# A change to a kernel

A Trainium2 kernel in raw Bass. Each change is traced through the code before it is run; then its result is given, and at the end why.

## The inputs

From the reference program:

~~~python
kernel_name = 'mk_adj_resnorm_d2_adj_r2_d1f286'
~~~

The reference program's inputs, by name, type and shape:

~~~text
x: float32 [128, 64, 256]
adj: bool [128, 64, 64]
L0_gnn_Wq: float32 [256, 256]
L0_gnn_bq: float32 [256]
L0_gnn_Wk: float32 [256, 256]
L0_gnn_bk: float32 [256]
L0_gnn_Wv: float32 [256, 256]
L0_gnn_bv: float32 [256]
L0_gnn_Wo: float32 [256, 256]
L0_gnn_bo: float32 [256]
L1_gnn_W: float32 [4, 256, 256]
L1_gnn_bW: float32 [4, 256]
L1_gnn_attn: float32 [4, 256, 256]
L1_gnn_A_w: float32 [256, 1024]
L1_gnn_fc_w: float32 [256, 256]
L1_gnn_g1_w: float32 [256, 256]
L1_gnn_g2_w: float32 [256, 256]
L1_gnn_gbias: float32 [256]
~~~

## The kernel

This version passes the check below. Parts that the changes do not touch are left out, as marked.

~~~python
import numpy as np
import concourse.bass as bass
from concourse import mybir
from contextlib import ExitStack
F32 = mybir.dt.float32
F32R = mybir.dt.float32r
BF16 = mybir.dt.bfloat16
U8 = mybir.dt.uint8
ACT = mybir.ActivationFunctionType
ALU = mybir.AluOpType
AX = mybir.AxisListType
GRAPHS, S, D = 128, 64, 256
P = 128
HEADS, HD = 8, 32
H2 = 4
NG = 8
NP = NG // 2
TOK = NG * S
GROUPS = GRAPHS // NG
DC = D // P
JB = HEADS // 2
KC = H2 * DC
SCALE = float(1.0 / np.sqrt(HD))
NEG = 1.0e9
EPS = 1e-5
BANKS = 4
# ... lines 27 to 34 stand in the diff
          "hf1": 1,
          "cat0": 2, "cat1": 3, "cat2": 0, "cat3": 1, "cat4": 2, "cat5": 3, "cat6": 0, "cat7": 1,
          "ha0": 2, "ha1": 3, "z0": 0, "z1": 1, "R0": 0, "R1": 1}
BANK_OF = {"A": A_BANK, "B": B_BANK}
U_TILES = [(q2, c, b) for q2 in range(2) for c in range(DC) for b in range(2)]
def stage_kernel(nc, x, xT, adjS, adjT, masks, eye, wq, bq, wk, bk, wv, bv, wo, bo,
                 Wn, attn, AwT, fcn, g1T, g2T, gb, out):
    ctx = ExitStack()
    with ctx:
        def sem(name):
            return ctx.enter_context(nc.semaphore(name))
        place = [0]
        def at(name, shape, dt, offset):
            return nc.alloc_sbuf_tensor_at(name, shape, dt, offset=offset)
# ... lines 49 to 54 left out
        def region(nbytes):
            off = base + place[0]
            place[0] += (nbytes + 31) // 32 * 32
            return off
        def sb(name, shape, dt=F32):
            return at(name, shape, dt, region(size(shape, dt)))
        def pair(name, shape):
            return sb(name + "_hi", shape, F32R), sb(name + "_lo", shape, F32R)
        Wq, Wk, Wv, Wo = (pair(n, [P, DC, D]) for n in ("wq", "wk", "wv", "wo"))
        Wt = pair("wt", [P, DC, H2 * D])
        G = pair("g", [P, DC, H2 * D])
        FF = pair("ff", [P, DC, 2 * D])
        Aw = pair("aw", [P, KC, D])
        G2 = pair("g2", [P, DC, D])
        bias_q, bias_k, bias_v = (sb(n, [P, DC]) for n in ("bias_q", "bias_k", "bias_v"))
        bo_all = sb("bo_all", [P, D])
        ident = sb("ident", [P, P])
        mask_static = sb("mask_static", [P, JB - 1, S], BF16)
        eye2 = sb("eye2", [P, S])
        half = sb("half", [P, NP])
        x_hi, x_lo = pair("x", [P, DC, TOK])
        r_q, r_S, r_PT = region(4096), region(8192), region(8192)
        qT = at("qT", [P, DC, TOK], F32, r_q)
        Abuf = at("Abuf", [P, NP, H2, S], F32, r_q)
        kT = sb("kT", [P, DC, TOK])
        probs = at("probs", [P, JB, TOK], F32, r_S)
# ... lines 81 to 90 stand in the diff
        T = at("T", [P, DC, H2, TOK], F32, r_cat)
        cat_hi = at("cat_hi", [P, KC, TOK], F32R, r_cat)
        cat_lo = at("cat_lo", [P, KC, TOK], F32R, r_cat + 16384)
        U_hi = at("U_hi", [P, DC, H2, TOK], F32R, r_U)
        U_lo = at("U_lo", [P, DC, H2, TOK], F32R, r_U + 16384)
        haT_hi = at("haT_hi", [P, DC, TOK], F32R, r_U)
        haT_lo = at("haT_lo", [P, DC, TOK], F32R, r_U + 4096)
        th = at("th", [P, DC, TOK], F32, r_U + 8192)
        res = at("res", [P, NP, D], F32, r_U + 12288)
# ... lines 100 to 106 stand in the diff
        stats1, stats2 = (sb(n, [P, NP, 6]) for n in ("stats1", "stats2"))
        mv1, mv2 = (sb(n, [P, NP, 2]) for n in ("mv1", "mv2"))
        rstd1, rstd2, var1, from1 = (sb(n, [P, NP]) for n in ("rstd1", "rstd2", "var1", "from1"))
        W_nat = at("W_nat", [P, DC * H2, D + 1], F32, r_cat)
        attn_nat = at("attn_nat", [P, DC, H2, D], F32, r_cat + 8256)
        M1 = at("M1", [P, DC, H2, D], F32, r_cat + 16448)
        fc_nat = at("fc_nat", [P, DC, D], F32, r_cat + 24640)
        g1_raw = at("g1_raw", [P, DC, D], F32, r_cat + 26688)
        ff_sum = at("ff_sum", [P, DC, D], F32, r_cat + 28736)
        gb_all = at("gb_all", [P, D], F32, r_cat + 30784)
        raw_q, raw_k, raw_v, raw_o = (at(n, [P, DC, D], F32, r_U + 2048 * i)
                                      for i, n in enumerate(("raw_q", "raw_k", "raw_v", "raw_o")))
        raw_A = at("raw_A", [P, KC, D], F32, r_U + 8192)
        raw_g2 = at("raw_g2", [P, DC, D], F32, r_U + 16384)
        raw_m = at("raw_m", [P, JB - 1, S], F32, r_U + 18432)
        w_sum = at("w_sum", [P, DC * H2], F32, r_U + 19200)
        w_off = at("w_off", [P, DC * H2], F32, r_U + 19232)
        fc_sum = at("fc_sum", [P, DC], F32, r_U + 19264)
# ... lines 125 to 128 left out
        fullA, takenA, fullB, takenB = ([sem(f"{n}{b}") for b in range(BANKS)]
# ... lines 130 to 132 left out
        early_in = [sem(f"early_in{n}") for n in range(4)]
        nat_in, attn_in, late_in, bias_in, mask_in, eye_in, ident_in, gate_in, rows_in = (
            sem(n) for n in ("nat_in", "attn_in", "late_in", "bias_in", "mask_in", "eye_in", "ident_in", "gate_in",
                             "rows_in"))
        xT_in, x_in, adjS_in, adjT_in, stored = (sem(n) for n in ("xT_in", "x_in", "adjS_in", "adjT_in", "stored"))
        early_hi, late_hi, weights_ready, late_ready, consts_ready = (
            sem(n) for n in ("early_hi", "late_hi", "weights_ready", "late_ready", "consts_ready"))
        sum_W, off_W, W_ready, sum_fc, fc_ready = (
            sem(n) for n in ("sum_W", "off_W", "W_ready", "sum_fc", "fc_ready"))
        set_full, set_read, set_hi, ff_hi, ff_ready = (
            sem(n) for n in ("set_full", "set_read", "set_hi", "ff_hi", "ff_ready"))
        x_hi_ready, x_ready, or_ready, mask_ready, xb_ready = (
            sem(n) for n in ("x_hi_ready", "x_ready", "or_ready", "mask_ready", "xb_ready"))
        max_ready, shifted, exp_ready, sum_ready, den_ready, probs_ready = (
            sem(n) for n in ("max_ready", "shifted", "exp_ready", "sum_ready", "den_ready", "probs_ready"))
# ... lines 148 to 153 stand in the diff
        e_ready, resT_ready, res_ready, stats2_ready, mv2_ready, root2, rstd2_ready, out_ready = (
            sem(n) for n in ("e_ready", "resT_ready", "res_ready", "stats2_ready", "mv2_ready", "root2",
                             "rstd2_ready", "out_ready"))
        passed = sem("passed")
        def carried(eng):
            eng.sem_inc(passed, 1)
# ... lines 160 to 163 left out
        def bank_of(which, name):
            return BANK[which][BANK_OF[which][name]]
# ... lines 166 to 170 left out
        def filled(ins, which, name):
            ins.then_inc(FULL[which][BANK_OF[which][name]], 1)
# ... lines 173 to 176 left out
        def take(ins, which, name):
            ins.then_inc(TAKEN[which][BANK_OF[which][name]], 1)
        def await_taken(eng, which, name, g):
            b, count = before(which, name, g)
            eng.wait_ge(TAKEN[which][b], count + 1)
# ... lines 182 to 190 left out
        def tile_cols(t, p):
            return t[:, p * P:p * P + P]
        def even_first(t):
            return t.rearrange("p (q b n) -> p b q n", q=NP, b=2)
# ... lines 195 to 200 left out
        def _(sp):
            def load(dst, src, s):
                sp.dma_start(dst, src).then_inc(s, 16)
            def xT_load(g):
                load(x_raw[:], xT[bass.ds(g, 1)].rearrange("o p c t -> (o p) c t"), xT_in)
            def adjS_load(g):
                for half_ in range(2):
                    load(adjS_u8[half_ * S:half_ * S + S], adjS[bass.ds(g, 1)].rearrange("o s b t -> (o s) b t"), adjS_in)
# ... lines 209 to 221 left out
            for half_ in range(2):
                load(eye2[half_ * S:half_ * S + S], eye[0:S, 0:S], eye_in)
            load(ident[:], eye, ident_in)
# ... lines 225 to 232 left out
            def adjT_load(g):
                if later(g):
                    sp.wait_ge(A_ready, g * 2)
                    carried(sp)
                load(adjT_u8[:], adjT[bass.ds(g, 1)].rearrange("o m p n -> (o m) p n"), adjT_in)
            def next_loads(g):
                for c in range(DC):
                    for b in range(2):
                        await_taken(sp, "A", f"attn{c}{b}", g - 1)
                carried(sp)
                xT_load(g)
                sp.wait_ge(or_ready, g)
# ... lines 245 to 251 stand in the diff
                sp.wait_ge(out_ready, g * NP + NP)
                carried(sp)
                sp.dma_start(out[bass.ds(g, 1)].rearrange("o p t d -> t (o p) d"), res[:]).then_inc(stored, 16)
            def turn(A, B, more):
                if B is not None:
                    adjT_load(B)
# ... lines 258 to 262 left out
            whole(sp, turn)
            store(GROUPS - 1)
            sp.wait_ge(stored, 16 * GROUPS)
        @block.tensor
        def _(pe):
# ... lines 268 to 271 left out
            def dense(out, terms, first=True, last=True):
                for n, (a, b, asel, bsel) in enumerate(terms):
                    ins = product(out, a, b, asel, bsel, first and n == 0, last and n == len(terms) - 1)
                return ins
# ... lines 276 to 279 left out
            def M1_products(ns):
# ... lines 281 to 283 left out
                for n in ns:
                    hh, pc = n // DC, n % DC
                    bank = set_bank(n)
                    for oc in range(DC):
                        ins = pe.matmul(bank[:, 0:D], attn_nat[:, oc, hh, pc * P:pc * P + P],
                                        W_nat[:, oc * H2 + hh, 0:D], start=oc == 0, stop=oc == DC - 1)
                    ins.then_inc(set_full, 1)
            def G_products(ns):
                if 0 in ns:
                    pe.wait_ge(set_read, H2 * DC)
                for n in ns:
                    hh, dc = n // DC, n % DC
                    bank = set_bank(8 + n)
                    for pc in range(DC):
                        ins = pe.matmul(bank[:, 0:D], M1[:, pc, hh, dc * P:dc * P + P],
                                        W_nat[:, pc * H2 + hh, 0:D], start=pc == 0, stop=pc == DC - 1)
                    ins.then_inc(set_full, 1)
            def W_transposed():
                for n in range(4):
                    dc, two = n // 2, n % 2
                    bank = set_bank(16 + n)
                    for i in range(4):
                        hh, oc = 2 * two + i // DC, i % DC
                        ins = pe.transpose(bank[:, i * P:i * P + P], W_nat[:, oc * H2 + hh, dc * P:dc * P + P], ident[:])
                    ins.then_inc(set_full, 1)
            def gate_weights():
# ... lines 310 to 312 left out
                for dc in range(DC):
                    for oc in range(DC):
                        ins = pe.transpose(bank[:, dc * D + oc * P:dc * D + oc * P + P],
                                           fc_nat[:, oc, dc * P:dc * P + P], ident[:])
                ins.then_inc(set_full, 1)
                bank = set_bank(21)
                for dc in range(DC):
                    for oc in range(DC):
                        ins = pe.matmul(bank[:, dc * D:dc * D + D], fc_nat[:, oc, dc * P:dc * P + P], g1_raw[:, oc, :],
                                        start=oc == 0, stop=oc == DC - 1)
                ins.then_inc(set_full, 1)
            def queries(g):
# ... lines 325 to 327 left out
                for c in range(DC):
                    bank = claim(pe, "A", f"q{c}", g)
                    filled(dense(bank[:], [
                        (Wq, (x_hi, x_lo), lambda t, k=k: t[:, k, c * P:c * P + P], lambda t, k=k: t[:, k, :])
                        for k in range(DC)]), "A", f"q{c}")
            def keys(g):
                if not later(g):
                    pe.wait_ge(weights_ready, 2)
                for c in range(DC):
                    bank = claim(pe, "A", f"k{c}", g)
                    filled(dense(bank[:], [
                        (Wk, (x_hi, x_lo), lambda t, k=k: t[:, k, c * P:c * P + P], lambda t, k=k: t[:, k, :])
                        for k in range(DC)]), "A", f"k{c}")
            def values(g, t2):
                if not later(g):
                    pe.wait_ge(weights_ready, 3)
                bank = claim(pe, "A", f"v{t2}", g)
                for q in range(2):
                    p = 2 * t2 + q
                    ins = dense(bank[:, q * D:q * D + D], [
                        ((x_hi, x_lo), Wv, lambda t, k=k: tile_cols(t[:, k, :], p), lambda t, k=k: t[:, k, :])
                        for k in range(DC)])
                filled(ins, "A", f"v{t2}")
            def scores(g, banks, graphs):
                if 0 in banks and 0 in graphs:
                    for n in ("q0", "q1", "k0", "k1"):
                        await_taken(pe, "A", n, g)
# ... lines 355 to 357 left out
                for b in graphs:
                    for c in range(DC):
                        for j in banks:
                            rows = slice(HD * j, HD * j + HD)
                            ins = pe.matmul(bank_of("A", f"score{j}")[c * S:c * S + S, b * S:b * S + S],
                                            qT[rows, c, b * S:b * S + S], kT[rows, c, b * S:b * S + S],
                                            start=True, stop=True)
                            if b == NG - 1 and c == DC - 1:
                                filled(ins, "A", f"score{j}")
            def probs_T(g, js):
                if not later(g) and 0 in js:
                    pe.wait_ge(ident_in, 16)
                for j in js:
                    pe.wait_ge(probs_ready, g * JB + (j + 1))
                    bank = claim(pe, "A", f"probT{j}", g)
                    for p in range(NP):
# ... lines 374 to 381 stand in the diff
                    carried(pe)
                    for p in range(NP):
                        for j in range(JB):
                            for b in range(2):
                                ins = pe.matmul(bank_of("A", f"attn{c}{b}")[HD * j:HD * j + HD, p * S:p * S + S],
                                                v[b * S:b * S + S, p, c * P + HD * j:c * P + HD * j + HD],
                                                PT[b * S:b * S + S, j, p, c * S:c * S + S], start=True, stop=True)
                                if p == NP - 1 and j == JB - 1:
                                    filled(ins, "A", f"attn{c}{b}")
            def project(g):
                if not later(g):
                    pe.wait_ge(weights_ready, 4)
                for c in range(DC):
                    for b in range(2):
                        await_taken(pe, "A", f"attn{c}{b}", g)
                for t2 in range(2):
                    bank = claim(pe, "A", f"y{t2}", g)
                    for q in range(2):
                        p = 2 * t2 + q
                        ins = dense(bank[:, q * D:q * D + D], [
                            ((at_hi, at_lo), Wo, lambda t, k=k: tile_cols(t[:, k, :], p), lambda t, k=k: t[:, k, :])
                            for k in range(DC)])
                    filled(ins, "A", f"y{t2}")
            def h_T(g):
                pe.wait_ge(h_ready, g * NP + NP)
# ... lines 407 to 413 stand in the diff
                    if not later(g):
                        pe.wait_ge(set_read, SETUP)
                    for c in range(DC):
                        await_taken(pe, "A", f"hT{c}", g)
                bank = claim(pe, "B", f"T{n}", g)
                filled(dense(bank[:], [
                    (G, (hT_hi, hT_lo), lambda t, k=k: t[:, k, n * P:n * P + P], lambda t, k=k: t[:, k, :])
                    for k in range(DC)]), "B", f"T{n}")
            def h_fc(g, c):
# ... lines 423 to 425 left out
                filled(dense(bank[:], [
                    (FF, (hT_hi, hT_lo), lambda t, k=k: t[:, k, c * P:c * P + P], lambda t, k=k: even_first(t[:, k, :]))
                    for k in range(DC)]), "B", f"hf{c}")
            def adj_scores(g):
                for n in range(KC - BANKS, KC):
                    await_taken(pe, "B", f"T{n}", g)
                pe.wait_ge(hT_ready, g + 1)
                for q2 in range(2):
                    bank = claim(pe, "B", f"adj{q2}", g)
                    for q in range(2):
                        for k in range(DC):
                            for b in range(2):
                                first = (2 * (2 * q2 + q) + b) * S
                                ins = pe.matmul(
                                    bank[b * S:b * S + S, q * D:q * D + D].rearrange("p (h n) -> p h n", h=H2),
                                    hT[:, k, first:first + S], T[:, k, :, first:first + S], start=k == 0, stop=k == DC - 1)
# ... lines 442 to 459 stand in the diff
                        await_taken(pe, "B", f"U{q2}{c}{b}", g)
                for n in ns:
                    bank = claim(pe, "B", f"cat{n}", g)
                    filled(dense(bank[:], [
                        (Wt, (U_hi, U_lo), lambda t, k=k: t[:, k, n * P:n * P + P], lambda t, k=k: t[:, k, n // DC, :])
                        for k in range(DC)]), "B", f"cat{n}")
            def h_a(g):
                if not later(g):
                    pe.wait_ge(late_ready, 2)
                for c in range(DC):
                    bank = claim(pe, "B", f"ha{c}", g)
                    for k in range(KC):
                        if c == 0:
                            await_taken(pe, "B", f"cat{k}", g)
                        ins = product(bank[:], Aw, (cat_hi, cat_lo), lambda t: t[:, k, c * P:c * P + P],
                                      lambda t: t[:, k, :], k == 0, k == KC - 1)
                    filled(ins, "B", f"ha{c}")
# ... lines 477 to 483 left out
            def gate_a(g):
                pe.wait_ge(haT_ready, g * DC + DC)
                for c in range(DC):
                    filled(dense(bank_of("B", f"z{c}")[:], [
                        (G2, (haT_hi, haT_lo), lambda t, k=k: t[:, k, c * P:c * P + P], lambda t, k=k: t[:, k, :])
                        for k in range(DC)], first=False), "B", f"z{c}")
            def res_T(g):
                pe.wait_ge(resT_ready, g * DC + DC)
                for q2 in range(2):
                    bank = claim(pe, "B", f"R{q2}", g)
                    for q in range(2):
                        for c in range(DC):
                            ins = pe.transpose(bank[:, q * D + c * P:q * D + c * P + P],
                                               tile_cols(rT[:, c, :], 2 * q2 + q), ident[:])
                    filled(ins, "B", f"R{q2}")
            def turn(A, B, more):
                if B is None:
                    queries(0)
                    keys(0)
                    M1_products(range(2))
                    for two in (0, 2):
# ... lines 505 to 514 stand in the diff
                    project(0)
                    W_transposed()
                    gate_weights()
                    queries(1)
                    h_T(0)
                    keys(1)
                    return
                for n in range(KC):
                    T_tile(B, n)
                    if A is not None and 0 <= n - SCORES_FROM < 4:
                        two, part = (n - SCORES_FROM) // 2 * 2, (n - SCORES_FROM) % 2 * (NG // 2)
# ... lines 526 to 538 stand in the diff
                heads_out(B, range(KC // 2))
                if A is not None:
                    project(A)
                heads_out(B, range(KC // 2, KC))
                h_a(B)
                gate_h(B)
                if A is not None:
# ... lines 546 to 553 left out
        def _(act):
            def x_split(g):
                act.wait_ge(xT_in, g * 16 + 16)
                act.activation(x_hi[:], x_raw[:], ACT.Copy).then_inc(x_hi_ready, 1)
            def early():
                for n, (w, raw) in enumerate(((Wq, raw_q), (Wk, raw_k), (Wv, raw_v))):
                    act.wait_ge(early_in[n], 16)
                    act.activation(w[0][:], raw[:], ACT.Copy).then_inc(early_hi, 1)
                    if n == 0:
                        x_split(0)
            def masks_in():
                act.wait_ge(mask_in, 16)
                act.activation(mask_static[:], raw_m[:], ACT.Copy).then_inc(consts_ready, 1)
            def out_weight():
                act.wait_ge(early_in[3], 16)
                act.activation(Wo[0][:], raw_o[:], ACT.Copy).then_inc(early_hi, 1)
            def late():
                act.wait_ge(late_in, 16 * 2)
                for w, raw in ((Aw, raw_A), (G2, raw_g2)):
                    act.activation(w[0][:], raw[:], ACT.Copy).then_inc(late_hi, 1)
            def M1_copies(ns):
                for n in ns:
                    act.wait_ge(set_full, n + 1)
                    act.activation(M1[:, n % DC, n // DC, :], bankB[n % BANKS][:, 0:D], ACT.Copy) \
                       .then_inc(set_read, 1)
            def G_high(ns):
                for n in ns:
                    hh, dc = n // DC, n % DC
                    act.wait_ge(set_full, 8 + n + 1)
                    act.activation(G[0][:, dc, hh * D:hh * D + D], bankB[n % BANKS][:, 0:D], ACT.Copy).then_inc(set_hi, 1)
            def W_high():
                for n in range(4):
                    dc, two = n // 2, n % 2
                    act.wait_ge(set_full, 16 + n + 1)
                    act.activation(Wt[0][:, dc, two * 2 * D:two * 2 * D + 2 * D], bankB[n][:], ACT.Copy).then_inc(set_hi, 1)
            def gate_high():
                act.wait_ge(set_full, 21)
                act.activation(FF[0][:, :, 0:D], pairs_of(bankB[0]), ACT.Copy).then_inc(set_hi, 1)
                act.wait_ge(set_read, SETUP)
                act.activation(FF[0][:, :, D:2 * D], ff_sum[:], ACT.Copy).then_inc(ff_hi, 1)
# ... lines 594 to 597 left out
                    bank = await_tile(act, "A", f"q{c}", g)
                    take(act.activation(qT[:, c, :], bank[:], ACT.Identity, bias=bias_q[:, c:c + 1]), "A", f"q{c}")
            def keys(g):
                for c in range(DC):
                    bank = await_tile(act, "A", f"k{c}", g)
                    take(act.activation(kT[:, c, :], bank[:], ACT.Identity, bias=bias_k[:, c:c + 1]), "A", f"k{c}")
            def values(g, t2):
                bank = await_tile(act, "A", f"v{t2}", g)
                take(act.activation(v[:, 2 * t2:2 * t2 + 2, :], pairs_of(bank), ACT.Copy), "A", f"v{t2}")
            def exps(g, j):
                act.wait_ge(shifted, g * JB + (j + 1))
                act.activation(probs[:, j, :], probs[:, j, :], ACT.Exp, scale=SCALE).then_inc(exp_ready, 1)
            def probs_T(g, js):
                for j in js:
                    bank = await_tile(act, "A", f"probT{j}", g)
                    take(act.activation(PT[:, j, :, :], bank[:].rearrange("p (q s) -> p q s", q=NP), ACT.Copy),
                         "A", f"probT{j}")
            def attention(g):
                for c in range(DC):
                    for b in range(2):
                        bank = await_tile(act, "A", f"attn{c}{b}", g)
                        act.activation(of_graph(at_hi, c, b), bank[:, 0:D].rearrange("p (q s) -> p q s", q=NP), ACT.Identity,
                                       bias=bias_v[:, c:c + 1]).then_inc(at_hi_ready, 1)
            def h_T(g):
                for c in range(DC):
                    bank = await_tile(act, "A", f"hT{c}", g)
                    act.activation(hT_hi[:, c, :], bank[:], ACT.Copy).then_inc(hT_hi_ready, 1)
            def T_out(g, n):
                bank = await_tile(act, "B", f"T{n}", g)
                take(act.activation(T[:, n % DC, n // DC, :], bank[:], ACT.Copy), "B", f"T{n}")
            def h_fc(g, c):
                bank = await_tile(act, "B", f"hf{c}", g)
# ... lines 630 to 639 stand in the diff
                    carried(act)
                for c in range(DC):
                    for b in range(2):
                        bank = await_tile(act, "B", f"U{q2}{c}{b}", g)
                        first = b * D + q2 * P
                        act.activation(U_hi[:, c, :, first:first + P], bank[:].rearrange("p (h t) -> p h t", h=H2),
                                       ACT.Copy).then_inc(U_hi_ready, 1)
            def cat_high(g, ns):
                for n in ns:
                    bank = await_tile(act, "B", f"cat{n}", g)
                    act.activation(cat_hi[:, n, :], bank[:], ACT.Relu).then_inc(cat_hi_ready, 1)
            def h_a(g):
                for c in range(DC):
                    bank = await_tile(act, "B", f"ha{c}", g)
                    act.activation(haT_hi[:, c, :], bank[:], ACT.Copy).then_inc(haT_hi_ready, 1)
            def gate(g):
                for c in range(DC):
                    bank = await_tile(act, "B", f"z{c}", g)
                    ins = act.activation(th[:, c, :], bank[:], ACT.Tanh, scale=0.5)
                    take(ins, "B", f"z{c}")
            def res_out(g):
                if later(g):
                    act.wait_ge(stored, g * 16)
                    carried(act)
                for q2 in range(2):
                    bank = await_tile(act, "B", f"R{q2}", g)
                    take(act.activation(res[:, 2 * q2:2 * q2 + 2, :], pairs_of(bank), ACT.Copy), "B", f"R{q2}")
            def turn(A, B, more):
                if B is None:
# ... lines 669 to 673 left out
                    exps(0, 0)
                    values(0, 0)
                    M1_copies(range(2, 3))
                    exps(0, 1)
                    M1_copies(range(3, 6))
                    exps(0, 2)
# ... lines 680 to 689 stand in the diff
                    late()
                    x_split(1)
                    W_high()
# ... lines 693 to 698 stand in the diff
                    T_out(B, n)
                    if A is not None and n in EXP_AFTER:
                        exps(A, EXP_AFTER.index(n))
                h_fc(B, 0)
# ... lines 703 to 715 stand in the diff
                cat_high(B, range(KC // 2))
# ... lines 717 to 722 stand in the diff
                gate(B)
                if more:
                    queries(A + 1)
                    keys(A + 1)
                res_out(B)
            whole(act, turn)
        @block.vector
        def _(dve):
            def low(out, bank, hi, bias=0.0, op=ALU.add):
                return dve.scalar_tensor_tensor(out=out, in0=bank, scalar=bias, in1=hi.bitcast(F32), op0=op,
                                                op1=ALU.subtract)
            def mask(g):
# ... lines 735 to 737 left out
                dve.tensor_tensor(adj_or[:], adjS_u8[:], eye2[:, 0:S].unsqueeze(1).to_broadcast([P, NG, S]),
                                  ALU.max).then_inc(or_ready, 1)
            def early_low(n, w, raw):
                dve.wait_ge(early_hi, n + 1)
                dve.tensor_tensor(w[1][:], raw[:], w[0][:].bitcast(F32), ALU.subtract).then_inc(weights_ready, 1)
            def early():
                early_low(0, Wq, raw_q)
                dve.wait_ge(x_hi_ready, 1)
                dve.tensor_tensor(x_lo[:], x_raw[:], x_hi[:].bitcast(F32), ALU.subtract).then_inc(x_ready, 1)
                early_low(1, Wk, raw_k)
            def shifted_weights():
# ... lines 749 to 751 left out
                dve.tensor_tensor(w_off[:], W_nat[:, :, D], w_sum[:], ALU.subtract).then_inc(off_W, 1)
                dve.wait_ge(off_W, 1)
                dve.scalar_tensor_tensor(out=W_nat[:, :, 0:D], in0=w_off[:].unsqueeze(2).to_broadcast([P, DC * H2, D]),
# ... lines 755 to 774 left out
            def gate_low():
# ... lines 776 to 784 left out
                dve.tensor_tensor(FF[1][:, :, D:2 * D], ff_sum[:], FF[0][:, :, D:2 * D].bitcast(F32), ALU.subtract) \
                   .then_inc(ff_ready, 1)
            def shift(g, j):
                bank = await_tile(dve, "A", f"score{j}", g)
                if j == 0 and not later(g):
                    dve.wait_ge(consts_ready, 2)
                if j == JB - 1:
                    dve.wait_ge(mask_ready, g + 1)
                m = adj_or[:] if j == JB - 1 else mask_static[:, j:j + 1, :].to_broadcast([P, NG, S])
                view = probs[:, j, :].rearrange("p (b t) -> p b t", b=NG)
                take(dve.tensor_tensor(view, bank[:].rearrange("p (b t) -> p b t", b=NG), m, ALU.add),
                     "A", f"score{j}")
                await_taken(dve, "A", f"score{j}", g)
                dve.tensor_reduce(mx[:, j, :], view, AX.X, ALU.max).then_inc(max_ready, 1)
                dve.wait_ge(max_ready, g * JB + (j + 1))
                dve.tensor_tensor(view, view, mx[:, j, :].unsqueeze(2).to_broadcast([P, NG, S]), ALU.subtract) \
                   .then_inc(shifted, 1)
            def total(g, j):
                dve.wait_ge(exp_ready, g * JB + (j + 1))
                dve.tensor_reduce(den[:, j, :], probs[:, j, :].rearrange("p (b t) -> p b t", b=NG), AX.X,
                                  ALU.add).then_inc(sum_ready, 1)
                dve.wait_ge(sum_ready, g * JB + (j + 1))
# ... lines 807 to 814 left out
                total(g, 2)
                total(g, 3)
            def masked(g):
                dve.wait_ge(adjT_in, g * 16 + 16)
                for q2 in range(2):
                    part = slice(2 * q2, 2 * q2 + 2)
# ... lines 821 to 827 stand in the diff
                    hi, lo = (t[:, c, :, first:first + P] for t in (U_hi, U_lo))
                    dve.wait_ge(U_hi_ready, g * len(U_TILES) + (n + 1))
                    take(low(lo, bank_of("B", f"U{q2}{c}{b}")[:].rearrange("p (h t) -> p h t", h=H2), hi),
                         "B", f"U{q2}{c}{b}")
            def attention(g):
                for c in range(DC):
                    for b in range(2):
                        bank = bank_of("A", f"attn{c}{b}")[:, 0:D].rearrange("p (q s) -> p q s", q=NP)
                        dve.wait_ge(at_hi_ready, g * 4 + (2 * c + b + 1))
                        take(low(of_graph(at_lo, c, b), bank, of_graph(at_hi, c, b), bias_v[:, c:c + 1]),
                             "A", f"attn{c}{b}")
            def cat_low(g, ns):
                for n in ns:
                    dve.wait_ge(cat_hi_ready, g * KC + (n + 1))
                    take(low(cat_lo[:, n, :], bank_of("B", f"cat{n}")[:], cat_hi[:, n, :], 0.0, ALU.max), "B", f"cat{n}")
            def moments(g, src, stats, mv, stats_sem, mv_sem):
                for p in range(NP):
                    dve.bn_stats(stats[:, p, :], src[:, p, :]).then_inc(stats_sem, 1)
                dve.wait_ge(stats_sem, g * NP + NP)
                carried(dve)
                for p in range(NP):
                    dve.bn_aggr(mv[:, p, :], stats[:, p, :]).then_inc(mv_sem, 1)
            def residual(g):
                dve.wait_ge(xb_ready, g + 1)
                for t2 in range(2):
                    bank = await_tile(dve, "A", f"y{t2}", g)
                    part = y[:, 2 * t2:2 * t2 + 2, :]
                    take(dve.tensor_tensor(part, pairs_of(bank), part, ALU.add), "A", f"y{t2}")
                for t2 in range(2):
                    await_taken(dve, "A", f"y{t2}", g)
                moments(g, y, stats1, mv1, stats1_ready, mv1_ready)
# ... lines 859 to 865 stand in the diff
                    dve.wait_ge(hT_hi_ready, g * DC + (c + 1))
                    take(low(hT_lo[:, c, :], bank_of("A", f"hT{c}")[:], hT_hi[:, c, :]), "A", f"hT{c}")
            def h_a(g, c):
                bank = bank_of("B", f"ha{c}")
                dve.wait_ge(haT_hi_ready, g * DC + (c + 1))
                low(haT_lo[:, c, :], bank[:], haT_hi[:, c, :]).then_inc(haT_ready, 1)
                await_taken(dve, "B", f"hf{c}", g)
                dve.tensor_tensor(hf[:, c, :], hf[:, c, :], bank[:], ALU.subtract)
                new = rT[:, c, :].rearrange("p (b q n) -> p b q n", b=2, q=NP)
                take(dve.tensor_tensor(new, even_first(hT[:, c, :]), bank[:].rearrange("p (b q n) -> p b q n", b=2, q=NP),
                                       ALU.add), "B", f"ha{c}")
            def gated(g):
                for c in range(DC):
                    await_taken(dve, "B", f"ha{c}", g)
                    await_taken(dve, "B", f"z{c}", g)
# ... lines 881 to 885 left out
            def norm(g):
                for q2 in range(2):
                    await_taken(dve, "B", f"R{q2}", g)
                moments(g, res, stats2, mv2, stats2_ready, mv2_ready)
                dve.wait_ge(rstd2_ready, g + 1)
                for p in range(NP):
                    dve.tensor_scalar(res[:, p, :], res[:, p, :], mv2[:, p, 0:1], rstd2[:, p:p + 1], ALU.subtract,
                                      ALU.mult).then_inc(out_ready, 1)
            def turn(A, B, more):
                if B is None:
# ... lines 896 to 905 left out
                    G_low(range(5, H2 * DC))
# ... lines 907 to 915 left out
                if A is not None:
# ... lines 917 to 919 left out
                if A is not None:
                    attention(A)
                cat_low(B, range(KC // 2))
                if A is not None:
                    residual(A)
                cat_low(B, range(KC // 2, KC - 2))
                if A is not None:
# ... lines 927 to 932 left out
                if A is not None:
# ... lines 934 to 938 left out
        def _(pool):
            pool.memset(half[:], -0.5).then_inc(consts_ready, 1)
            def x_low(g):
                pool.wait_ge(x_hi_ready, g + 1)
                pool.tensor_tensor(x_lo[:], x_raw[:], x_hi[:].bitcast(F32), ALU.subtract).then_inc(x_ready, 1)
            def mask(g):
                pool.wait_ge(or_ready, g + 1)
                carried(pool)
                pool.tensor_scalar(adj_or[:], adj_or[:], NEG, -NEG, ALU.mult, ALU.add).then_inc(mask_ready, 1)
            def late():
# ... lines 949 to 954 stand in the diff
                if later(g):
                    await_taken(pool, "B", "ha1", g - 1)
                    carried(pool)
                pool.tensor_tensor(hT[:], hT_hi[:].bitcast(F32), hT_lo[:].bitcast(F32), ALU.add).then_inc(hT_ready, 1)
# ... lines 959 to 964 stand in the diff
            def probs_scaled(g):
                for j in range(JB):
                    pool.wait_ge(den_ready, g * JB + (j + 1))
                    view = probs[:, j, :].rearrange("p (b t) -> p b t", b=NG)
                    pool.tensor_tensor(view, view, den[:, j, :].unsqueeze(2).to_broadcast([P, NG, S]), ALU.mult) \
                        .then_inc(probs_ready, 1)
            def root_1(g):
                pool.wait_ge(mv1_ready, g * NP + NP)
                carried(pool)
                pool.tensor_scalar(var1[:], mv1[:, :, 1], EPS, None, ALU.add).then_inc(root1, 1)
                pool.wait_ge(root1, g * 3 + 1)
                pool.tensor_tensor(rstd1[:], var1[:], half[:], ALU.pow).then_inc(root1, 1)
                pool.wait_ge(root1, g * 3 + 2)
                pool.tensor_tensor(var1[:], var1[:], rstd1[:], ALU.mult).then_inc(root1, 1)
                pool.wait_ge(root1, g * 3 + 3)
                pool.tensor_tensor(from1[:], mv1[:, :, 0], var1[:], ALU.subtract).then_inc(from1_ready, 1)
            def root_2(g):
                pool.wait_ge(mv2_ready, g * NP + NP)
                carried(pool)
# ... lines 984 to 986 left out
            def turn(A, B, more):
                if B is None:
                    mask(0)
                    x_and_bias(0)
                    probs_scaled(0)
                    x_low(1)
# ... lines 993 to 998 stand in the diff
                    root_2(B - 1)
                if A is not None:
                    probs_scaled(A)
                    x_and_bias(A)
                if more:
# ... lines 1004 to 1009 stand in the diff
                    hT_whole(A)
            whole(pool, turn)
            root_2(GROUPS - 1)
def kernel(**inputs):
    import concourse.bacc as _bacc
    from concourse.bass_utils import run_bass_kernel_spmd as _run
# ... lines 1016 to 1019 left out
    def heads_first(w):
        return w.reshape(JB, 2, HD, -1).transpose(1, 0, 2, 3).reshape(D, -1)
    sq = np.arange(S)
    r, f = sq // 8, sq % 8
    dr, df = np.abs(r[:, None] - r[None]), np.abs(f[:, None] - f[None])
    diag = np.eye(S, dtype=bool)
# ... lines 1026 to 1028 left out
    masks = masks.reshape(JB - 1, 2, S, S).transpose(1, 2, 0, 3).reshape(P, JB - 1, S)
    W, bW = a["L1_gnn_W"], a["L1_gnn_bW"]
    arrays = {
        "x": x.reshape(GROUPS, NP, P, D),
        "xT": x.reshape(GROUPS, TOK, DC, P).transpose(0, 3, 2, 1),
        "adjS": adj.reshape(GROUPS, NG, S, S).transpose(0, 2, 1, 3),
        "adjT": adj.reshape(GROUPS, NP, 2, S, S).transpose(0, 2, 4, 1, 3).reshape(GROUPS, P, NP, S),
# ... lines 1036 to 1041 left out
        "Wn": np.concatenate([W, bW[:, :, None]], axis=2).reshape(H2, DC, P, D + 1).transpose(2, 1, 0, 3),
        "attn": a["L1_gnn_attn"].reshape(H2, DC, P, D).transpose(2, 1, 0, 3),
# ... lines 1044 to 1053 left out
    out = nc.dram_tensor("out_0", (GROUPS, NP, P, D), F32, kind="ExternalOutput").ap()
    stage_kernel(nc, out=out, **args)
    got = _run(nc, [{f"in_{k}": t for k, t in arrays.items()}], core_ids=[0])
    return got.results[0]["out_0"].reshape(GROUPS, 2, 2, 2, S, D).transpose(0, 2, 3, 1, 4, 5).reshape(GRAPHS, S, D)
~~~

## The check

Each version is built for the chip and then run in the instruction-level simulator with its race detector on. The run must end, and the outputs must be finite and agree with the reference within bounds. A version can fail by a data race, a semaphore race, a deadlock, NaN or inf, wrong values, a read of memory that it has not written, or a refusal by the build. The simulator fills memory that was never written with NaN and refuses most reads of bytes that still belong to an earlier tile. The race detector takes semaphore waits and drains, with what follows from them, as order. Queue order serves between TensorE's matmuls and transposes, except in the row-tile case below; on another engine it does not order a compute instruction's write after an earlier compute instruction's read, whatever the distance. It also counts as data races, when nothing orders them, two engines on one PSUM bank and 32-partition quadrant, reads included; two matmuls from different row tiles of one tiling mode into one bank and quadrant; and two Pool instructions in which different Q7 cores both read or both write the same 16 partitions, the cores being counted from each operand's start partition. A wait on an engine's compute instruction covers its earlier compute instructions. Most reads of SBUF or PSUM bytes last written under another tensor's name are refused, padding included.

## Change 1, to the kernel above

~~~diff
--- before.py
+++ after.py
@@ -27,8 +27,8 @@
 SCORES_FROM = 1
 EXP_AFTER = (4, 5, 7)
 SETUP = 22
-A_BANK = {"q0": 0, "q1": 1, "k0": 2, "k1": 3, "score0": 0, "score1": 1, "score2": 2, "score3": 3, "v0": 0,
-          "probT0": 1, "probT1": 2, "probT2": 3, "probT3": 0, "v1": 1, "attn00": 2, "attn01": 3, "attn10": 0, "attn11": 1,
+A_BANK = {"q0": 0, "q1": 1, "k0": 2, "k1": 3, "score0": 0, "score1": 1, "score2": 2, "score3": 3, "v0": 0, "v1": 1,
+          "probT0": 2, "probT1": 3, "probT2": 0, "probT3": 1, "attn00": 2, "attn01": 3, "attn10": 0, "attn11": 1,
           "y0": 2, "y1": 3, "hT0": 2, "hT1": 3}
 B_BANK = {"T0": 2, "T1": 3, "T2": 0, "T3": 1, "T4": 2, "T5": 3, "T6": 0, "T7": 1, "hf0": 2,
           "adj0": 3, "adj1": 0, "U000": 1, "U001": 2, "U010": 3, "U011": 0, "U100": 1, "U101": 2, "U110": 3, "U111": 0,
@@ -81,10 +81,12 @@
         at_hi = at("at_hi", [P, DC, TOK], F32R, r_S)
         at_lo = at("at_lo", [P, DC, TOK], F32R, r_S + 4096)
         PT = at("PT", [P, JB, NP, P], F32, r_PT)
+        A_hi = at("A_hi", [P, NP, H2, S], F32R, r_PT)
+        A_lo = at("A_lo", [P, NP, H2, S], F32R, r_PT + 4096)
         x_raw = at("x_raw", [P, DC, TOK], F32, r_PT)
         v = sb("v", [P, NP, D])
         y = sb("y", [P, NP, D])
-        h = sb("h", [P, NP, D])
+        h_hi, h_lo = pair("h", [P, NP, D])
         hT_hi, hT_lo = pair("hT", [P, DC, TOK])
         hT = sb("hT", [P, DC, TOK])
         r_cat, r_U = region(32768), region(32768)
@@ -100,7 +102,7 @@
         rT = at("rT", [P, DC, TOK], F32, r_U + 16384)
         hf = sb("hf", [P, DC, TOK])
         adjS_u8 = sb("adjS_u8", [P, NG, S], U8)
-        adj_or = sb("adj_or", [P, NG, S], BF16)
+        adj_or = at("adj_or", [P, NG, S], BF16, r_U + 20480)
         adjT_u8 = sb("adjT_u8", [P, NP, S], U8)
         mx = sb("mx", [P, JB, NG])
         den = sb("den", [P, JB, NG])
@@ -148,6 +150,8 @@
         at_hi_ready, stats1_ready, mv1_ready, root1, from1_ready, h_ready, hT_hi_ready, hT_ready = (
             sem(n) for n in ("at_hi_ready", "stats1_ready", "mv1_ready", "root1", "from1_ready",
                              "h_ready", "hT_hi_ready", "hT_ready"))
+        A_masked, A_hi_ready, h_hi_ready, h_lo_ready = (
+            sem(n) for n in ("A_masked", "A_hi_ready", "h_hi_ready", "h_lo_ready"))
         tanh_ready, A_ready, U_hi_ready, cat_hi_ready, haT_hi_ready, haT_ready, gate_tanh = (
             sem(n) for n in ("tanh_ready", "A_ready", "U_hi_ready", "cat_hi_ready", "haT_hi_ready",
                              "haT_ready", "gate_tanh"))
@@ -245,7 +249,9 @@
                 carried(sp)
                 adjS_load(g)
             def x_next(g):
-                sp.wait_ge(h_ready, g * NP)
+                for c in range(DC):
+                    await_taken(sp, "A", f"hT{c}", g - 1)
+                sp.wait_ge(h_lo_ready, g)
                 carried(sp)
                 x_load(g)
             def store(g):
@@ -374,8 +380,8 @@
                         ins = pe.transpose(bank[:, p * P:p * P + P], tile_cols(probs[:, j, :], p), ident[:])
                     filled(ins, "A", f"probT{j}")
             def attention(g):
-                for n in ("probT1", "probT2", "probT3", "v1"):
-                    await_taken(pe, "A", n, g)
+                for j in range(JB):
+                    await_taken(pe, "A", f"probT{j}", g)
                 for c in range(DC):
                     for b in range(2):
                         claim(pe, "A", f"attn{c}{b}", g)
@@ -407,7 +413,7 @@
                 for c in range(DC):
                     bank = claim(pe, "A", f"hT{c}", g)
                     for p in range(NP):
-                        ins = pe.transpose(tile_cols(bank[:], p), h[:, p, c * P:c * P + P], ident[:])
+                        ins = pe.transpose(tile_cols(bank[:], p), y[:, p, c * P:c * P + P], ident[:])
                     filled(ins, "A", f"hT{c}")
             def T_tile(g, n):
                 if n == 0:
@@ -442,18 +448,21 @@
                     filled(ins, "B", f"adj{q2}")
             def gathered(g, q2):
                 pe.wait_ge(A_ready, g * 2 + (q2 + 1))
+                pe.wait_ge(h_lo_ready, g + 1)
                 for c in range(DC):
                     for b in range(2):
                         claim(pe, "B", f"U{q2}{c}{b}", g)
                     carried(pe)
                     for q in range(2):
-                        for b in range(2):
-                            p, rows = 2 * q2 + q, slice(b * S, b * S + S)
-                            bank = bank_of("B", f"U{q2}{c}{b}")[:].rearrange("p (h q n) -> p h q n", h=H2, q=2)
-                            ins = pe.matmul(bank[:, :, q, :], h[rows, p, c * P:c * P + P], Abuf[rows, p, :, :],
-                                            start=True, stop=True)
-                            if q == 1:
-                                filled(ins, "B", f"U{q2}{c}{b}")
+                        p = 2 * q2 + q
+                        for n, (hs, As) in enumerate(((h_lo, A_hi), (h_hi, A_lo), (h_hi, A_hi))):
+                            for b in range(2):
+                                rows = slice(b * S, b * S + S)
+                                bank = bank_of("B", f"U{q2}{c}{b}")[:].rearrange("p (h q n) -> p h q n", h=H2, q=2)
+                                ins = pe.matmul(bank[:, :, q, :], hs[rows, p, c * P:c * P + P], As[rows, p, :, :],
+                                                start=n == 0, stop=n == 2)
+                                if q == 1 and n == 2:
+                                    filled(ins, "B", f"U{q2}{c}{b}")
             def heads_out(g, ns):
                 if 0 in ns:
                     for q2, c, b in U_TILES[-BANKS:]:
@@ -505,10 +514,10 @@
                         scores(0, range(two, two + 2), range(NG))
                     values(0, 0)
                     M1_products(range(2, H2 * DC))
+                    values(0, 1)
                     probs_T(0, range(2))
                     G_products(range(4))
                     probs_T(0, range(2, JB))
-                    values(0, 1)
                     G_products(range(4, 5))
                     attention(0)
                     G_products(range(5, H2 * DC))
@@ -526,13 +535,15 @@
                         scores(A, range(two, two + 2), range(part, part + NG // 2))
                 h_fc(B, 0)
                 adj_scores(B)
+                if A is not None:
+                    values(A, 0)
                 gathered(B, 0)
                 if A is not None:
-                    values(A, 0)
+                    values(A, 1)
+                    probs_T(A, range(2))
                 gathered(B, 1)
                 if A is not None:
-                    probs_T(A, range(JB))
-                    values(A, 1)
+                    probs_T(A, range(2, JB))
                 h_fc(B, 1)
                 if A is not None:
                     attention(A)
@@ -630,10 +641,16 @@
                 take(act.activation(hf[:, c, :], bank[:], ACT.Copy), "B", f"hf{c}")
             def adj_tanh(g):
                 for q2 in range(2):
+                    part = slice(2 * q2, 2 * q2 + 2)
                     bank = await_tile(act, "B", f"adj{q2}", g)
-                    ins = act.activation(Abuf[:, 2 * q2:2 * q2 + 2, :, :],
-                                         bank[:].rearrange("p (q h n) -> p q h n", q=2, h=H2), ACT.Tanh)
+                    ins = act.activation(Abuf[:, part, :, :], bank[:].rearrange("p (q h n) -> p q h n", q=2, h=H2),
+                                         ACT.Tanh)
                     take(ins, "B", f"adj{q2}")
+                    act.wait_ge(A_masked, g * 2 + (q2 + 1))
+                    act.activation(A_hi[:, part, :, :], Abuf[:, part, :, :], ACT.Copy).then_inc(A_hi_ready, 1)
+            def h_high(g):
+                act.wait_ge(h_ready, g * NP + NP)
+                act.activation(h_hi[:], y[:], ACT.Copy).then_inc(h_hi_ready, 1)
             def U_high(g, q2):
                 if q2 == 0 and later(g):
                     act.wait_ge(stored, g * 16)
@@ -680,10 +697,10 @@
                     M1_copies(range(6, H2 * DC))
                     out_weight()
                     exps(0, 3)
+                    values(0, 1)
                     probs_T(0, range(2))
                     G_high(range(4))
                     probs_T(0, range(2, JB))
-                    values(0, 1)
                     G_high(range(4, 5))
                     attention(0)
                     G_high(range(5, H2 * DC))
@@ -693,6 +710,7 @@
                     gate_high()
                     queries(1)
                     h_T(0)
+                    h_high(0)
                     keys(1)
                     return
                 for n in range(KC):
@@ -703,13 +721,15 @@
                 if A is not None:
                     exps(A, JB - 1)
                 adj_tanh(B)
+                if A is not None:
+                    values(A, 0)
                 U_high(B, 0)
                 if A is not None:
-                    values(A, 0)
+                    values(A, 1)
+                    probs_T(A, range(2))
                 U_high(B, 1)
                 if A is not None:
-                    probs_T(A, range(JB))
-                    values(A, 1)
+                    probs_T(A, range(2, JB))
                 h_fc(B, 1)
                 if A is not None:
                     attention(A)
@@ -717,6 +737,8 @@
                 if more:
                     x_split(A + 1)
                 cat_high(B, range(KC // 2, KC))
+                if A is not None:
+                    h_high(A)
                 h_a(B)
                 if A is not None:
                     h_T(A)
@@ -821,7 +843,10 @@
                     await_taken(dve, "B", f"adj{q2}", g)
                     dve.tensor_tensor(Abuf[:, part, :, :], Abuf[:, part, :, :],
                                       adjT_u8[:, part, :].unsqueeze(2).to_broadcast([P, 2, H2, S]), ALU.mult) \
-                       .then_inc(A_ready, 1)
+                       .then_inc(A_masked, 1)
+                    dve.wait_ge(A_hi_ready, g * 2 + (q2 + 1))
+                    dve.tensor_tensor(A_lo[:, part, :, :], Abuf[:, part, :, :], A_hi[:, part, :, :].bitcast(F32),
+                                      ALU.subtract).then_inc(A_ready, 1)
             def U_low(g):
                 for n, (q2, c, b) in enumerate(U_TILES):
                     first = b * D + q2 * P
@@ -859,7 +884,7 @@
             def new_h(g):
                 dve.wait_ge(from1_ready, g + 1)
                 for p in range(NP):
-                    dve.tensor_scalar(h[:, p, :], y[:, p, :], from1[:, p:p + 1], rstd1[:, p:p + 1], ALU.subtract,
+                    dve.tensor_scalar(y[:, p, :], y[:, p, :], from1[:, p:p + 1], rstd1[:, p:p + 1], ALU.subtract,
                                       ALU.mult).then_inc(h_ready, 1)
             def h_T(g):
                 for c in range(DC):
@@ -949,6 +974,9 @@
                 for n, (w, raw) in enumerate(((Aw, raw_A), (G2, raw_g2))):
                     pool.wait_ge(late_hi, n + 1)
                     pool.tensor_tensor(w[1][:], raw[:], w[0][:].bitcast(F32), ALU.subtract).then_inc(late_ready, 1)
+            def h_low(g):
+                pool.wait_ge(h_hi_ready, g + 1)
+                pool.tensor_tensor(h_lo[:], y[:], h_hi[:].bitcast(F32), ALU.subtract).then_inc(h_lo_ready, 1)
             def hT_whole(g):
                 for c in range(DC):
                     await_taken(pool, "A", f"hT{c}", g)
@@ -959,6 +987,9 @@
             def x_and_bias(g):
                 if not later(g):
                     pool.wait_ge(rows_in, 16 * 2)
+                else:
+                    pool.wait_ge(at_hi_ready, g * 4 + 4)
+                    carried(pool)
                 pool.wait_ge(x_in, g * 16 + 16)
                 pool.tensor_tensor(y[:], y[:], bo_all[:, 0:D].unsqueeze(1).to_broadcast([P, NP, D]), ALU.add) \
                     .then_inc(xb_ready, 1)
@@ -993,6 +1024,7 @@
                     root_1(0)
                     late()
                     mask(1)
+                    h_low(0)
                     hT_whole(0)
                     return
                 if later(B):
@@ -1004,6 +1036,7 @@
                     x_low(A + 1)
                 if A is not None:
                     root_1(A)
+                    h_low(A)
                 if more:
                     mask(A + 1)
                 if A is not None:
~~~

### Trace

1. Hunks in order.
- A_BANK: v1 is listed before the probT entries. The probT banks become 2, 3, 0, 1.
- Buffers: A_hi (r_PT) and A_lo (r_PT+4096) are new aliases of PT, and A_hi also of x_raw. h becomes h_hi/h_lo.
- adj_or moves to r_U+20480, 1024 bytes.
- New semaphores: A_masked, A_hi_ready, h_hi_ready, h_lo_ready.
- SP x_next waits on hT taken and h_lo_ready.
- PE: attention waits on four probT; h_T transposes y; gathered runs three products from h_hi/h_lo and A_hi/A_lo.
- PE turn: values(0,1) comes earlier. In the steady turn, values(A,0) precedes gathered(B,0), then values(A,1) and probs_T(A, 0..1), then gathered(B,1), then probs_T(A, 2..3).
- Act: A_hi copies, h_high, and the same reorder.
- DVE: masked produces A_lo, and new_h writes y in place.
- Pool: h_low, and x_and_bias waits on at_hi_ready.

2. Bank order for A, tallied by bank.
- Bank 0: q0, score0, v0, probT2, attn10.
- Bank 1: q1, score1, v1, probT3, attn11.
- Bank 2: k0, score2, probT0, attn00, y0, hT0.
- Bank 3: k1, score3, probT1, attn01, y1, hT1.
PE fills v0, v1, probT0..3 in that order in both turns, and Act evacuates in that order. The claim order therefore agrees with the dictionary order. Attention no longer waits on v1 by name. Bank 1's probT3 follows v1 in that bank, Act takes v1 before probT3, and the wait on probT3 covers the earlier Act copy of v.

3. New space for adj_or: [P,8,64] BF16 is 1024 bytes, at r_U+20480..21503. rT ends at 16384+4096 = 20480, and the setup tensors end near r_U+19296, so neither overlaps it. U_lo spans r_U+16384..32767 and does overlap. Does U_low(B) overwrite a mask still to be read? shift(A,3) reads adj_or on DVE and is followed by `await_taken(dve, "A", f"score{j}", g)` on that very instruction; a later U_low on DVE is thus ordered, provided shift precedes it, which the exps(A,3) placement before adj_tanh(B) implies. The next mask's placement against the readers of U_lo lies in omitted DVE lines and stays undecided.

4. The split of the adjacency. In adj_tanh, Act writes Abuf, DVE masks it after taken, and A_masked is raised. Act waits `A_masked, g * 2 + (q2 + 1)` and writes A_hi; DVE waits on A_hi_ready and writes A_lo, raising A_ready. For g=0 the values are 1 then 2. Act and DVE alternate without a cycle. The operands are SBUF, and the F32R tensors are bitcast on subtraction, as the weights are.

5. Aliasing inside r_PT, in bytes per partition. PT is [P,4,4,128] F32, so one j is 4*128*4 = 2048 bytes: j=0 is 0..2047, j=1 is 2048..4095, j=2 is 4096..6143, j=3 is 6144..8191. A_hi is [P,4,4,64]: one p is 1024 bytes, so p=0,1 (q2=0) occupy 0..2047 and p=2,3 (q2=1) occupy 2048..4095. A_lo has q2=0 at 4096..6143 and q2=1 at 6144..8191.
PT j=1 therefore lies exactly on the A_hi half that gathered(B,1) reads.

6. Question: is PT j=1 of group A written only after gathered(B,1) has read A_hi? Take turn(A=1, B=0). PE order is gathered(0,0), values(1,1), probs_T(1, range(2)), gathered(0,1). Act order is U_high(0,0), values(1,1), probs_T(1, range(2)), U_high(0,1).
Act's copy is `act.activation(PT[:, j, :, :], bank[:]...)` after `await_tile(act, "A", f"probT{j}", g)`. For j=1 that needs only the probT1 transposes, which PE issues before gathered(0,1). The read is `As[rows, p, :, :]` with As = A_hi and p = 2, 3.

7. Could a wait order it either way? gathered(0,1) waits for A_ready >= 2, h_lo_ready >= 1 and the claims of U100..U111. Those claims need U000..U011 taken by DVE, whose wait is U_hi_ready, raised by Act in U_high(0,0), earlier than the PT copy in Act's program. None of these follows the PT j=1 copy, so write-before-read is not established. In the other direction, Act's probs_T waits on probT0 and probT1 fills only, both earlier than gathered(0,1) on PE. U_high(0,1), which would wait for the gather, comes after the copy on Act. The two accesses are unordered between two engines. The overlap is real on all partitions: rows 0..63 and 64..127 are both read, and the copy writes 128.

8. PT j=0 by contrast covers A_hi q2=0, whose reads end in the U0cb fills. Act has awaited all four in U_high(0,0) before probs_T, so that half is ordered. For PT j=2, 3 (the A_lo bytes), Act has passed U_high(0,1), whose four fills cover gathered(0,1). Only j=1 lacks such a wait.

9. PSUM in gathered: for each b there is a separate bank (c=0, q2=0: banks 1 and 3), so the two row tiles do not share one. In a bank, the q=0 group finishes its three products before q=1's start clears bits; the Trainium skill (PSUM) says that clear covers the whole bank but leaves data, so the finished q=0 sums survive.

10. y in place of h. new_h writes y, h_high waits `h_ready, g * NP + NP`, and h_low waits on h_hi_ready. x_next waits on hT taken and h_lo_ready before reloading y. PE's transposes of y precede hT fills, and h_hi's read precedes h_lo_ready. This reload is covered.

11. Deadlock check: Pool's wait on at_hi_ready comes after probs_scaled(A), which feeds probs_T and then attention. Act's h_high(A) comes after x_split(A+1), which feeds Pool's x_low and root_1. No cycle shows in the printed lines.

12. Ranking: the PT j=1 copy against gathered(B,1)'s read of A_hi is unordered in every turn with both groups, starting at turn(1,0). If the copy lands first, the read would meet bytes last written under PT's name, or wrong values; that depends on timing. The missing order does not. The forecast is a data race on r_PT+2048..4095.

Verdict before the run: it fails with a data race (chance of passing: 4 in 100).

### Result

The version failed with a data race.

~~~text
RaceCondition: Single-core race (core 0)
WRITE(PT_83) without proper synchronization with prior op READ(A_hi_84) which is DVE instruction #91, but this WRITE is only synchronized with DVE instructions through #90.
Prior Instruction I-3585 : DVE TensorTensor wait:S[A_hi_ready]>=2 out=[dt.float32r@A_lo_85_set+512:[[1024, 128], [1, 512]]] in=[dt.float32@Abuf_78_set+512:[[1024, 128], [1, 512]], dt.float32@A_hi_84_set+512:[[1024, 128], [1, 512]]] op=AluOpType.subtract  update:S[A_ready]++1
Current Instruction I-2934 : ACT Activation wait:S[fullA3]>=9 out=[dt.float32@PT_83_set+512:[[2048, 128], [1, 512]]] in=[dt.float32@bankA3_set:[[512, 128], [1, 512]], 0, 1, 0] func=ActivationFunctionType.Copy  update:S[takenA3]++1
~~~

## Trying a fix

Steps 5 to 8 found it: I-2934, waiting only for `fullA3` >= 9, is the PT j=1 copy; +512 is byte 2048. The message names another reader of that A_hi half, DVE's `A_lo` subtraction I-3585. Moving j=1 behind `U_high(B, 1)` orders both readers.

~~~diff
--- before.py
+++ after.py
@@ -541,8 +541,8 @@
                 if A is not None:
                     values(A, 1)
-                    probs_T(A, range(2))
+                    probs_T(A, range(1))
                 gathered(B, 1)
                 if A is not None:
-                    probs_T(A, range(2, JB))
+                    probs_T(A, range(1, JB))
                 h_fc(B, 1)
                 if A is not None:
@@ -727,8 +727,8 @@
                 if A is not None:
                     values(A, 1)
-                    probs_T(A, range(2))
+                    probs_T(A, range(1))
                 U_high(B, 1)
                 if A is not None:
-                    probs_T(A, range(2, JB))
+                    probs_T(A, range(1, JB))
                 h_fc(B, 1)
                 if A is not None:
~~~

Act reaches the j=1 copy only after the U1 fills. Those follow PE's reads of `A_hi`, and PE waited for `A_ready`, which follows DVE's read. The j=0 copy remains early, behind the U0 fills. PE and Act move together, so the order and counts in every A bank stay the same and no cycle appears. The main risk is a hidden second fault, likeliest `adj_or` inside `U_lo`, whose safety rests on unprinted DVE lines. Chance of passing: 84 in 100.

The patched version passed the check.

The run confirms that the check finds no race once j=1 moves; the patched version was not run on a chip. It cures the fault: both readers of that half now precede the copy. It gives up the early place of one of the two `probT` steps, and j=0 keeps its own. By reading, either hunk alone would order the copy, so the pair holds more order than needed; neither was run alone.

## Why change 1 failed

The deciding rule is the check's: between two engines, order comes from waits and drains and what follows from them. Before the change, Act made every PT copy of a steady turn after `U_high(B, 1)`, and no adjacency tile lay over PT. The Trainium skill's architecture overview also calls unsynchronised concurrent access to the same memory a real hazard, so a chip could lose that half of `A_hi` before it is read (not run).

The trace in hindsight. The forecast of a data race was right. Steps 5 to 7 decided it: the overlap of 2048 bytes, and Act's copy ahead of `U_high(B, 1)`.

The trace named the PE read in `gathered(B,1)`; the message names DVE's subtraction of the same half. Both lacked the same order, and the message does not report the PE pair.

Step 9 is false at "c=0, q2=0: banks 1 and 3". U000 is bank 1 and U001 is bank 2; the separation of row tiles still holds.

Step 3 left the next mask against U_lo open on omitted DVE lines. The patched version leaves `adj_or` at `r_U + 20480` and passes, so the check finds no fault there. Its pass likewise finds none in the y reload or the new waits of steps 10 and 11.

To carry over. When a new buffer is overlaid on an old one, or the writes of either move, match the byte ranges slice by slice, and for each slice list every reader, including the engine that derives a second buffer from it, with the wait that puts it before the overwrite.
